# How the ScalarE GELU step of the attention half receives its wait value for slot reuse

A Trainium2 kernel in raw Bass, reviewed for correctness before it was run.

## The reference

~~~python
import numpy as np
import jax
import jax.numpy as jnp
def _softmax(x, axis=-1):
    return jax.nn.softmax(x, axis=axis)
def _gelu(x):
    return jax.nn.gelu(x, approximate=True)
def _silu(x):
    return jax.nn.silu(x)
def _sigmoid(x):
    return jax.nn.sigmoid(x)
def _layernorm(x, axis=-1, eps=1e-05):
    m = jnp.mean(x, axis=axis, keepdims=True)
    v = jnp.var(x, axis=axis, keepdims=True)
    return (x - m) / jnp.sqrt(v + eps)
def _scatter_add(tgt, idx, src, axis=0):
    return tgt.at[idx].add(src)
def _segment_sum(src, seg, n):
    return jax.ops.segment_sum(src, seg, n)
kernel_name = 'mk_adaln_attn_ffn_d1_seqx_r8_8e0554'
def setup_inputs(seed: int=0):
    np.random.seed(seed)
    _w = jnp.asarray
    def _rec_inputs():
        import jax
        import jax.numpy as jnp
        _rk = jax.random.key(seed)
        x = -0.000125 + 0.9999 * jax.random.normal(jax.random.fold_in(_rk, 1), (32, 32, 512), jnp.float32)
        _lenS = 32 - jax.random.randint(jax.random.fold_in(_rk, 7), (32,), 0, max(1, 32 // 4) + 1, jnp.int32)
        _lenS2 = 32 - jax.random.randint(jax.random.fold_in(_rk, 8), (32,), 0, max(1, 32 // 4) + 1, jnp.int32)
        cond_128 = 0.0061147 + 1.02565 * jax.random.normal(jax.random.fold_in(_rk, 11), (32, 128), jnp.float32)
        fside_S_0 = -0.022604 + 0.987366 * jax.random.normal(jax.random.fold_in(_rk, 12), (32,), jnp.float32)
        return (x, cond_128, fside_S_0)
    x, cond_128, fside_S_0 = _rec_inputs()
    def _L0_cond_setup():
        import jax, jax.numpy as jnp
        import numpy as np
        K = 8
        T = 1.0
        D_EMBD = 128
        IN_C = 32
        OUT_C = 32
        BS = 32
        H = 512
        HID = 128
        key = jax.random.key(seed)
        ks = jax.random.split(key, 10)
        s = lambda fan_in: 1.0 / np.sqrt(fan_in)
        return {'x': jax.random.normal(ks[0], (BS, IN_C, H), dtype=jnp.float32), 'embedding': jax.random.normal(ks[1], (BS, D_EMBD), dtype=jnp.float32), 'W0': jax.random.normal(ks[2], (D_EMBD, HID), dtype=jnp.float32) * s(D_EMBD), 'b0': jnp.zeros((HID,), dtype=jnp.float32), 'W1': jax.random.normal(ks[3], (HID, HID), dtype=jnp.float32) * s(HID), 'b1': jnp.zeros((HID,), dtype=jnp.float32), 'W2': jax.random.normal(ks[4], (HID, K), dtype=jnp.float32) * s(HID), 'b2': jnp.zeros((K,), dtype=jnp.float32), 'weight': jax.random.normal(ks[5], (K, OUT_C, IN_C, 1), dtype=jnp.float32) * s(IN_C), 'bias_k': jax.random.normal(ks[6], (K, OUT_C), dtype=jnp.float32) * 0.1}
    _L0_cond_all = _L0_cond_setup()
    _L0_cond_in = {k: v for k, v in _L0_cond_all.items() if k in ('W0', 'b0', 'W1', 'b1', 'W2', 'b2', 'weight', 'bias_k')}
    del _L0_cond_all
    def _L0_attn_setup():
        import math
        import jax, jax.numpy as jnp
        import numpy as np
        IN_F, OUT_F, HID = (512, 512, 512)
        WINDOW, STRIPES = (6, 3)
        def make_sparse_mask(n_in=IN_F, n_out=OUT_F, window=WINDOW, stripes=STRIPES):
            m = np.zeros((n_in, n_out), dtype=np.float32)
            stride = int(math.sqrt(n_in))
            for k in range(stripes):
                ps = stride * k
                for i in range(0, n_in, window):
                    m[ps + i:ps + i + window, i:i + window] = 1.0
            mb = m.astype(bool)
            return jnp.asarray((mb | mb.T).astype(np.float32))
        key = jax.random.key(seed)
        k1, k2, k3, k4 = jax.random.split(key, 4)
        scale = 1.0 / math.sqrt(IN_F)
        x = jax.random.normal(k1, (8, 96, IN_F), dtype=jnp.float32)
        w1 = jax.random.normal(k2, (HID, IN_F), dtype=jnp.float32) * scale
        w2 = jax.random.normal(k3, (OUT_F, HID), dtype=jnp.float32) * scale
        b2 = jax.random.normal(k4, (OUT_F,), dtype=jnp.float32) * scale
        return {'x': x, 'w1': w1, 'w2': w2, 'b2': b2, 'sparse_mask': make_sparse_mask()}
    _L0_attn_all = _L0_attn_setup()
    _L0_attn_in = {k: v for k, v in _L0_attn_all.items() if k in ('w1', 'w2', 'b2', 'sparse_mask')}
    del _L0_attn_all
    def _L0_cond2_setup():
        import jax, jax.numpy as jnp
        import numpy as np
        from jax import lax
        N, C_IN, L = (32, 32, 512)
        C_OUT, K, GROUPS = (32, 9, 4)
        C_DIM, PAD, STRIDE = (128, 4, 1)
        key = jax.random.key(seed)
        k1, k2, k3, k4, k5 = jax.random.split(key, 5)
        x = jax.random.normal(k1, (N, C_IN, L), dtype=jnp.float32)
        c = jax.random.normal(k2, (N, C_DIM), dtype=jnp.float32)
        weight = jax.random.normal(k3, (C_OUT, C_IN // GROUPS, K), dtype=jnp.float32)
        c_weight = jax.random.normal(k4, (C_OUT, C_DIM), dtype=jnp.float32)
        bias = jax.random.normal(k5, (C_OUT,), dtype=jnp.float32)
        return {'x': x, 'c': c, 'weight': weight, 'c_weight': c_weight, 'bias': bias}
    _L0_cond2_all = _L0_cond2_setup()
    _L0_cond2_in = {k: v for k, v in _L0_cond2_all.items() if k in ('weight', 'c_weight')}
    del _L0_cond2_all
    def _L0_ffn_setup():
        import jax, jax.numpy as jnp
        import numpy as np
        import math
        B, S, IN, OUT = (4, 256, 512, 512)
        E, R, K = (8, 64, 128)
        SCALE = 64.0 / 64.0
        MULTIPLIER = 1.0
        key = jax.random.key(seed)
        ks = jax.random.split(key, 6)
        return {'x': jax.random.normal(ks[0], (B, S, IN), jnp.float32), 'W_org': jax.random.normal(ks[1], (OUT, IN), jnp.float32) * 0.02, 'lora_down': jax.random.normal(ks[2], (E, IN, R), jnp.float32) * 0.02, 'lora_up': jax.random.normal(ks[3], (E, R, OUT), jnp.float32) * 0.02, 'lora_keys': jax.random.normal(ks[4], (E, K), jnp.float32), 'Wq': jax.random.normal(ks[5], (K, IN), jnp.float32) * 0.02}
    _L0_ffn_all = _L0_ffn_setup()
    _L0_ffn_in = {k: v for k, v in _L0_ffn_all.items() if k in ('W_org', 'lora_down', 'lora_up', 'lora_keys', 'Wq')}
    del _L0_ffn_all
    return {'x': x, 'cond_128': cond_128, 'fside_S_0': fside_S_0, 'L0_cond_W0': _L0_cond_in['W0'], 'L0_cond_b0': _L0_cond_in['b0'], 'L0_cond_W1': _L0_cond_in['W1'], 'L0_cond_b1': _L0_cond_in['b1'], 'L0_cond_W2': _L0_cond_in['W2'], 'L0_cond_b2': _L0_cond_in['b2'], 'L0_cond_weight': _L0_cond_in['weight'], 'L0_cond_bias_k': _L0_cond_in['bias_k'], 'L0_attn_w1': _L0_attn_in['w1'], 'L0_attn_w2': _L0_attn_in['w2'], 'L0_attn_b2': _L0_attn_in['b2'], 'L0_attn_sparse_mask': _L0_attn_in['sparse_mask'], 'L0_cond2_weight': _L0_cond2_in['weight'], 'L0_cond2_c_weight': _L0_cond2_in['c_weight'], 'L0_ffn_W_org': _L0_ffn_in['W_org'], 'L0_ffn_lora_down': _L0_ffn_in['lora_down'], 'L0_ffn_lora_up': _L0_ffn_in['lora_up'], 'L0_ffn_lora_keys': _L0_ffn_in['lora_keys'], 'L0_ffn_Wq': _L0_ffn_in['Wq']}
def reference(x, cond_128, fside_S_0, L0_cond_W0, L0_cond_b0, L0_cond_W1, L0_cond_b1, L0_cond_W2, L0_cond_b2, L0_cond_weight, L0_cond_bias_k, L0_attn_w1, L0_attn_w2, L0_attn_b2, L0_attn_sparse_mask, L0_cond2_weight, L0_cond2_c_weight, L0_ffn_W_org, L0_ffn_lora_down, L0_ffn_lora_up, L0_ffn_lora_keys, L0_ffn_Wq):
    import jax
    import jax.numpy as jnp
    def _L0_cond_ref(x, embedding, W0, b0, W1, b1, W2, b2, weight, bias_k):
        import jax, jax.numpy as jnp
        import numpy as np
        K = 8
        T = 1.0
        D_EMBD = 128
        IN_C = 32
        OUT_C = 32
        BS = 32
        H = 512
        HID = 128
        h = jax.nn.gelu(embedding @ W0 + b0, approximate=False)
        h = jax.nn.gelu(h @ W1 + b1, approximate=False)
        att = jax.nn.softmax((h @ W2 + b2) / T, axis=-1)
        agg_w = jnp.einsum('bk,koi->boi', att, weight[..., 0])
        agg_b = att @ bias_k
        out = jnp.einsum('boi,bih->boh', agg_w, x) + agg_b[:, :, None]
        return out
    def _L0_attn_ref(x, w1, w2, b2, sparse_mask):
        import math
        import jax, jax.numpy as jnp
        import numpy as np
        IN_F, OUT_F, HID = (512, 512, 512)
        WINDOW, STRIPES = (6, 3)
        def make_sparse_mask(n_in=IN_F, n_out=OUT_F, window=WINDOW, stripes=STRIPES):
            m = np.zeros((n_in, n_out), dtype=np.float32)
            stride = int(math.sqrt(n_in))
            for k in range(stripes):
                ps = stride * k
                for i in range(0, n_in, window):
                    m[ps + i:ps + i + window, i:i + window] = 1.0
            mb = m.astype(bool)
            return jnp.asarray((mb | mb.T).astype(np.float32))
        attn = jnp.einsum('ds,td->st', w1, w2) * sparse_mask
        y = jnp.einsum('bds,st->bdt', x, attn) + b2
        return jax.nn.gelu(y, approximate=False)
    def _L0_cond2_ref(x, c, weight, c_weight, bias):
        import jax, jax.numpy as jnp
        import numpy as np
        from jax import lax
        N, C_IN, L = (32, 32, 512)
        C_OUT, K, GROUPS = (32, 9, 4)
        C_DIM, PAD, STRIDE = (128, 4, 1)
        out = lax.conv_general_dilated(x, weight, window_strides=(STRIDE,), padding=[(PAD, PAD)], dimension_numbers=('NCH', 'OIH', 'NCH'), feature_group_count=GROUPS)
        ctx = jnp.einsum('nd,od->no', c, c_weight)
        out = out + ctx[:, :, None] + bias[None, :, None]
        return out
    def _L0_ffn_ref(x, W_org, lora_down, lora_up, lora_keys, Wq):
        import jax, jax.numpy as jnp
        import numpy as np
        import math
        B, S, IN, OUT = (4, 256, 512, 512)
        E, R, K = (8, 64, 128)
        SCALE = 64.0 / 64.0
        MULTIPLIER = 1.0
        base = jnp.einsum('bsi,oi->bso', x, W_org)
        q = jnp.einsum('bi,ki->bk', x.mean(axis=1), Wq)
        scores = jnp.einsum('bk,ek->be', q, lora_keys) / math.sqrt(K)
        coeffs = jax.nn.softmax(scores, axis=-1)
        h = jnp.einsum('bsi,eir->bser', x, lora_down)
        delta = jnp.einsum('be,bser,ero->bso', coeffs, h, lora_up)
        return base + delta * (SCALE * MULTIPLIER)
    x = x + _L0_attn_ref(_L0_cond_ref(x, cond_128, L0_cond_W0, L0_cond_b0, L0_cond_W1, L0_cond_b1, L0_cond_W2, L0_cond_b2, L0_cond_weight, L0_cond_bias_k), L0_attn_w1, L0_attn_w2, L0_attn_b2, L0_attn_sparse_mask)
    x = x + _L0_ffn_ref(_L0_cond2_ref(x, cond_128, L0_cond2_weight, L0_cond2_c_weight, fside_S_0), L0_ffn_W_org, L0_ffn_lora_down, L0_ffn_lora_up, L0_ffn_lora_keys, L0_ffn_Wq)
    return x
_drawn_inputs = setup_inputs
def setup_inputs(seed=0):
    import zlib
    import numpy as np
    out = dict(_drawn_inputs(seed))
    spreads = {'L0_cond_b0': (0.0, 0.8), 'L0_cond_b1': (0.0, 0.8), 'L0_cond_b2': (0.0, 0.8)}
    factors = {'L0_cond_W0': 6.85,
     'L0_cond_W1': 6.385,
     'L0_cond_W2': 5.921,
     'L0_cond_bias_k': 8.0,
     'L0_attn_b2': 4.471}
    for name, (base, spread) in spreads.items():
        noise = np.random.default_rng([zlib.crc32(name.encode()), seed]).standard_normal(out[name].shape)
        drawn = base * np.exp(spread * noise) if base else spread * noise
        out[name] = jnp.asarray(drawn.astype(out[name].dtype))
    for name, factor in factors.items():
        out[name] = (out[name] * factor).astype(out[name].dtype)
    return out
~~~

## The kernel before

This version passed the check below.

~~~python
from contextlib import ExitStack
import concourse.bass as bass
from concourse import mybir
ALU = mybir.AluOpType
ACT = mybir.ActivationFunctionType
AX = mybir.AxisListType
F32 = mybir.dt.float32
F32R = mybir.dt.float32r
P = 128
B, C, L = 32, 32, 512
NT = B * C // P
BT = P // C
Q = L // P
M = L // Q
KC, TAPS, GROUPS, PAD = 8, 9, 4, 4
E, R = 8, 64
HID = 128
TG = 2
NG = NT // TG
BG = TG * BT
NTG = TG * P
ROUTER_SCALE = 1.0 / (C * float(P) ** 0.5)
_PACK = [("emb_t", B), ("w0", HID), ("b0", 1), ("w1", HID), ("b1", 1), ("w2", KC), ("b2", KC),
         ("keys_t", E), ("ctx_w_t", C), ("ctx_bias", C), ("bias_k", C)]
_CONST = [("eye", B), ("batch_rows", P), ("batch_tile", NT), ("own_block", BT)]
def columns(parts):
    at, out = 0, {}
    for name, n in parts:
        out[name] = (at, at + n)
        at += n
    return out, at
PACK, PACK_N = columns(_PACK)
CONST, CONST_N = columns(_CONST)
def adaln_attn_ffn(nc, x, small, const, kernels_k, attn_w1, attn_w2t, mask, attn_b2, wq, conv_w,
                   ffn_w, lora_down, lora_up, out):
    with ExitStack() as ctx:
        def sb(name, shape, dt=F32):
            return ctx.enter_context(nc.sbuf_tensor(name, shape, dt))
        def sem(name):
            return ctx.enter_context(nc.semaphore(name))
        small_sb = sb("small_sb", [P, PACK_N])
        const_sb = sb("const_sb", [P, CONST_N])
        ones = sb("ones", [P, P])
        kernels_sb = sb("kernels_sb", [P, C, KC])
        wq_sb = sb("wq_sb", [P, L])
        conv_sb = sb("conv_sb", [P, 3, P])
        b2_sb = sb("b2_sb", [P, L])
        w1_raw = sb("w1_raw", [P, Q, L])
        w2_raw = sb("w2_raw", [P, Q, L])
        w1_hi = sb("w1_hi", [P, Q, L], F32R)
        w1_lo = sb("w1_lo", [P, Q, L], F32R)
        w2_hi = sb("w2_hi", [P, Q, L], F32R)
        w2_lo = sb("w2_lo", [P, Q, L], F32R)
        mask_sb = sb("mask_sb", [P, Q, L])
        s32 = sb("s32", [P, 2, L])
        s_hi = sb("s_hi", [P, Q, L], F32R)
        s_lo = sb("s_lo", [P, Q, L], F32R)
        x_slot = sb("x_slot", [P, 2, L])
        x1 = sb("x1", [P, NT, L])
        cond32 = sb("cond32", [P, 2, Q, P])
        cond_hi_sb = sb("cond_hi_sb", [P, 2, Q, P], F32R)
        cond_lo_sb = sb("cond_lo_sb", [P, 2, Q, P], F32R)
        y_gelu = sb("y_gelu", [P, 4, L])
        y32, gelu_sb = y_gelu[:, 0:2, :], y_gelu[:, 2:4, :]
        down_hi = sb("down_hi", [P, Q, L], F32R)
        down_lo = sb("down_lo", [P, Q, L], F32R)
        ffn_hi = sb("ffn_hi", [P, Q, L], F32R)
        ffn_lo = sb("ffn_lo", [P, Q, L], F32R)
        up_hi = sb("up_hi", [P, Q, L], F32R)
        up_lo = sb("up_lo", [P, Q, L], F32R)
        poly = sb("poly", [P, BG, M + 2])
        mix = sb("mix", [P, NT, BT, C])
        mix_rows = sb("mix_rows", [P, NT, C])
        mix_bias = sb("mix_bias", [P, NT, P])
        ctx_rows = sb("ctx_rows", [P, NT, P])
        att_rows = sb("att_rows", [P, NT, KC])
        folded_keys = sb("folded_keys", [P, Q, E])
        h1 = sb("h1", [P, B])
        h2 = sb("h2", [P, B])
        logits = sb("logits", [B, KC])
        att_max = sb("att_max", [B, 1])
        att_exp = sb("att_exp", [B, KC])
        att_sum = sb("att_sum", [B, 1])
        att_inv = sb("att_inv", [B, 1])
        att = sb("att", [B, KC])
        att_tiles = sb("att_tiles", [B, NT, KC])
        att_t = sb("att_t", [KC, B])
        zsum = sb("zsum", [P, Q, BG])
        router_max = sb("router_max", [BG, 1])
        router_bias = sb("router_bias", [BG, 1])
        router_exp = sb("router_exp", [BG, E])
        router_sum = sb("router_sum", [BG, 1])
        router_inv = sb("router_inv", [BG, 1])
        coef = sb("coef", [BG, E, R])
        coef_rows = sb("coef_rows", [P, Q, BG])
        mix_prod = y_gelu[:, :, :].rearrange("p a b -> p (a b)").rearrange("p (t o k) -> p t o k", t=NT, k=KC)
        down_raw, ffn_raw, up_raw = w1_raw, w2_raw, w1_raw
        z32 = mask_sb[:, 0:2, :].rearrange("p a b -> p (a b)").rearrange("p (q n) -> p q n", q=Q)
        h32 = mask_sb[:, 2:4, :].rearrange("p a b -> p (a b)").rearrange("p (q n) -> p q n", q=Q)
        def operand(t):
            return t[:, 0:2, :].rearrange("p a b -> p (a b)").rearrange("p (q n) -> p q n", q=Q)
        z_hi_sb, z_lo_sb, h_hi_sb, h_lo_sb = map(operand, (w1_hi, w1_lo, w2_hi, w2_lo))
        def part(name, rows=P):
            a, b = PACK[name]
            return small_sb[0:rows, a:b]
        def cpart(name, rows=P):
            a, b = CONST[name]
            return const_sb[0:rows, a:b]
        bank = [ctx.enter_context(nc.psum_tensor(f"bank{i}", [P, L], F32)) for i in range(8)]
        s_ps = bank[0:4]
        y_ps, out_ps = bank[0:2], bank[0:2]
        z_ps, ctx_ps = bank[2:4], bank[2:4]
        cond_ps, bias_ps, h_ps = bank[4:6], bank[4:6], bank[4:6]
        mlp_ps = router_ps = bank[6]
        h1_ps, h2_ps, logits_ps = mlp_ps[:, 0:B], mlp_ps[:, B:2 * B], mlp_ps[0:B, 2 * B:2 * B + KC]
        att_t_ps, att_rows_ps = mlp_ps[0:KC, 96:96 + B], mlp_ps[:, 128:128 + NT * KC]
        keys_ps = coef_ps = bank[7][:, 0:Q * E]
        small_in, const_in, kernels_in, wq_in = sem("small_in"), sem("const_in"), sem("kernels_in"), sem("wq_in")
        conv_in, b2_in, mask_in, x1_in = sem("conv_in"), sem("b2_in"), sem("mask_in"), sem("x1_in")
        w1_in = [sem(f"w1_in{d}") for d in range(Q)]
        w2_in = [sem(f"w2_in{d}") for d in range(Q)]
        down_in, ffn_in, up_in = sem("down_in"), sem("ffn_in"), sem("up_in")
        x_slot_in = [sem(f"x_slot_in{u}") for u in range(2)]
        w1_hi_ok, w1_lo_ok = sem("w1_hi_ok"), sem("w1_lo_ok")
        w2_hi_ok, w2_lo_ok = sem("w2_hi_ok"), sem("w2_lo_ok")
        ones_ok, zeros_ok = sem("ones_ok"), sem("zeros_ok")
        mlp_mm = sem("mlp_mm")
        gelus = sem("gelus")
        soft = sem("soft")
        att_exp_ok, att_mm = sem("att_exp_ok"), sem("att_mm")
        bias_terms, bias_mm, ctx_terms, ctx_mm = sem("bias_terms"), sem("bias_mm"), sem("ctx_terms"), sem("ctx_mm")
        ctx_ok, bias_ok, keys_mm, keys_ok, mix_ok = sem("ctx_ok"), sem("bias_ok"), sem("keys_mm"), sem("keys_ok"), sem("mix_ok")
        mix_step = sem("mix_step")
        s_mm, s_hi_ok, s_lo_ok = sem("s_mm"), sem("s_hi_ok"), sem("s_lo_ok")
        s_then_y = sem("s_then_y")
        split_hi, down_ok, ffn_ok, up_ok = sem("split_hi"), sem("down_ok"), sem("ffn_ok"), sem("up_ok")
        cond_mm, cond_biased, cond_hi, cond_lo = sem("cond_mm"), sem("cond_biased"), sem("cond_hi"), sem("cond_lo")
        y_mm = sem("y_mm")
        mix_then_x1 = sem("mix_then_x1")
        poly_in, conv_mm, z_ok, z_hi, z_lo = sem("poly_in"), sem("conv_mm"), sem("z_ok"), sem("z_hi"), sem("z_lo")
        zsum_ok, router_mm, router_step, router_exp_ok = sem("zsum_ok"), sem("router_mm"), sem("router_step"), sem("router_exp_ok")
        coef_ok, coef_mm, coef_rows_ok = sem("coef_ok"), sem("coef_mm"), sem("coef_rows_ok")
        h_mm, h_ok, h_hi, h_lo = sem("h_mm"), sem("h_ok"), sem("h_hi"), sem("h_lo")
        base_mm, out_mm, out_ok, out_stored = sem("base_mm"), sem("out_mm"), sem("out_ok"), sem("out_stored")
        block = ctx.enter_context(nc.Block())
        @block.sync
        def _(sp):
            sp.dma_start(small_sb[:, :], small).then_inc(small_in, 16)
            for d in range(Q):
                sp.dma_start(w1_raw[:, d, :], attn_w1[d]).then_inc(w1_in[d], 16)
                sp.dma_start(w2_raw[:, d, :], attn_w2t[d]).then_inc(w2_in[d], 16)
            sp.dma_start(mask_sb[:, :, :], mask).then_inc(mask_in, 16)
            sp.dma_start(b2_sb[:, :], attn_b2).then_inc(b2_in, 16)
            sp.dma_start(x1[:, :, :], x.rearrange("t p l -> p t l")).then_inc(x1_in, 16)
            sp.wait_ge(w1_hi_ok, Q)
            sp.wait_ge(w1_lo_ok, Q)
            sp.dma_start(down_raw[:, :, :], lora_down).then_inc(down_in, 16)
            sp.wait_ge(w2_hi_ok, Q)
            sp.wait_ge(w2_lo_ok, Q)
            sp.dma_start(ffn_raw[:, :, :], ffn_w).then_inc(ffn_in, 16)
            sp.dma_start(conv_sb[:, :, :], conv_w).then_inc(conv_in, 16)
            sp.wait_ge(down_ok, Q)
            sp.dma_start(up_raw[:, :, :], lora_up).then_inc(up_in, 16)
            def load_slot(t, u):
                sp.wait_ge(cond_mm, t - 1)
                sp.dma_start(x_slot[:, u, :], x[bass.ds(t, 1)].rearrange("t p l -> (t p) l")).then_inc(x_slot_in[u], 16)
            with sp.Fori(1, NT // 2) as q:
                load_slot(q * 2, 0)
                load_slot(q * 2 + 1, 1)
            def regroup(g):
                sp.wait_ge(mix_then_x1, g * TG + TG + 1)
                for u in range(TG):
                    for b in range(BT):
                        sp.dma_start(poly[:, u * BT + b, 1:M + 1],
                                     x1[C * b:C * (b + 1), bass.ds(g * TG + u, 1), :].rearrange("i t (r m) -> i (t r) m", r=Q)
                                     ).then_inc(poly_in, 16)
            def store(t):
                sp.wait_ge(out_ok, t + 1)
                sp.dma_start(out[bass.ds(t, 1)].rearrange("t p l -> (t p) l"), x1[:, bass.ds(t, 1), :].rearrange("p t l -> p (t l)")).then_inc(out_stored, 16)
            sp.wait_ge(zeros_ok, 2)
            regroup(0)
            sp.wait_ge(conv_mm, TG)
            regroup(1)
            with sp.Fori(1, NG - 1) as g:
                sp.wait_ge(conv_mm, g * TG + TG)
                regroup(g + 1)
                store(g * TG - TG)
                store(g * TG - TG + 1)
            for t in range(NT - 2 * TG, NT):
                store(t)
            sp.wait_ge(out_stored, 16 * NT)
        @block.gpsimd
        def _(pool):
            nc.gpsimd.memset(ones[:, :], 1.0).then_inc(ones_ok, 1)
            nc.gpsimd.memset(poly[:, :, 0:1], 0.0).then_inc(zeros_ok, 1)
            nc.gpsimd.memset(poly[:, :, M + 1:M + 2], 0.0).then_inc(zeros_ok, 1)
            pool.wait_ge(small_in, 16)
            nc.gpsimd.tensor_tensor(ctx_rows[:, :, :].rearrange("p t (b o) -> p (t b) o", o=C),
                                    part("emb_t").unsqueeze(2).broadcast_to([P, B, C]),
                                    part("ctx_w_t").unsqueeze(1).broadcast_to([P, B, C]), ALU.mult).then_inc(ctx_terms, 1)
            for d in range(Q):
                pool.wait_ge(w2_hi_ok, d + 1)
                nc.gpsimd.tensor_tensor(w2_lo[:, d, :], w2_raw[:, d, :], w2_hi[:, d, :].bitcast(F32), ALU.subtract).then_inc(w2_lo_ok, 1)
            n = 0
            for raw, hi, lo, loaded, done in ((down_raw, down_hi, down_lo, down_in, down_ok),
                                              (ffn_raw, ffn_hi, ffn_lo, ffn_in, ffn_ok),
                                              (up_raw, up_hi, up_lo, up_in, up_ok)):
                pool.wait_ge(loaded, 16)
                for d in range(Q):
                    n += 1
                    nc.gpsimd.tensor_copy(hi[:, d, :], raw[:, d, :]).then_inc(split_hi, 1)
                    pool.wait_ge(split_hi, n)
                    nc.gpsimd.tensor_tensor(lo[:, d, :], raw[:, d, :], hi[:, d, :].bitcast(F32), ALU.subtract).then_inc(done, 1)
        @block.scalar
        def _(act):
            act.dma_start(const_sb[:, :], const).then_inc(const_in, 16)
            act.dma_start(kernels_sb[:, :, :], kernels_k).then_inc(kernels_in, 16)
            act.dma_start(x_slot[:, 0, :], x[0]).then_inc(x_slot_in[0], 16)
            act.dma_start(x_slot[:, 1, :], x[1]).then_inc(x_slot_in[1], 16)
            act.dma_start(wq_sb[:, :], wq).then_inc(wq_in, 16)
            def w1_part(d):
                act.wait_ge(w1_in[d], 16)
                nc.scalar.copy(w1_hi[:, d, :], w1_raw[:, d, :]).then_inc(w1_hi_ok, 1)
            act.wait_ge(small_in, 16)
            act.wait_ge(mlp_mm, 1)
            nc.scalar.activation(h1[:, :], h1_ps, ACT.Gelu, bias=part("b0")).then_inc(gelus, 1)
            w1_part(0)
            act.wait_ge(mlp_mm, 2)
            nc.scalar.activation(h2[:, :], h2_ps, ACT.Gelu, bias=part("b1")).then_inc(gelus, 1)
            w1_part(1)
            w1_part(2)
            act.wait_ge(soft, 3)
            nc.scalar.activation(att_exp[:, :], logits[:, :], ACT.Exp, accum_out=att_sum[:, :]).then_inc(att_exp_ok, 1)
            w1_part(3)
            for q in range(Q):
                act.wait_ge(s_then_y, q + 1)
                nc.scalar.copy(s_hi[:, q, :], s32[:, q % 2, :]).then_inc(s_hi_ok, 1)
            def hi_of_cond(t, u, slot_used):
                act.wait_ge(cond_biased, t + 1)
                if slot_used:
                    act.wait_ge(y_mm, t - 1)
                nc.scalar.copy(cond_hi_sb[:, u], cond32[:, u]).then_inc(cond_hi, 1)
            def gelu(t, u):
                act.wait_ge(s_then_y, t + Q + 1)
                act.wait_ge(mix_then_x1, max(t, 1) if isinstance(t, int) else t)
                nc.scalar.activation(gelu_sb[:, u, :], y32[:, u, :], ACT.Gelu).then_inc(gelus, 1)
            hi_of_cond(0, 0, False)
            hi_of_cond(1, 1, False)
            gelu(0, 0)
            with act.Fori(0, NT // 2 - 1) as q:
                for k, u in ((q * 2 + 1, 1), (q * 2 + 2, 0)):
                    hi_of_cond(k + 1, 1 - u, True)
                    gelu(k, u)
            def hi_of_z(g, slot_used):
                act.wait_ge(z_ok, g * TG + TG)
                if slot_used:
                    act.wait_ge(base_mm, g)
                nc.scalar.copy(z_hi_sb, z32).then_inc(z_hi, 1)
            def router_exps(g):
                act.wait_ge(router_step, g * 3 + 2)
                nc.scalar.activation(router_exp[:, :], router_ps[0:BG, 0:E], ACT.Exp, bias=router_bias[:, :],
                                     scale=ROUTER_SCALE, accum_out=router_sum[:, :]).then_inc(router_exp_ok, 1)
            def hi_of_h(g, slot_used):
                if slot_used:
                    act.wait_ge(out_mm, g * TG)
                for v in range(2):
                    act.wait_ge(h_ok, g * 2 + v + 1)
                    nc.scalar.copy(h_hi_sb[:, 2 * v:2 * v + 2], h32[:, 2 * v:2 * v + 2]).then_inc(h_hi, 1)
            hi_of_z(0, False)
            gelu(NT - 1, 1)
            router_exps(0)
            hi_of_h(0, False)
            with act.Fori(1, NG) as g:
                hi_of_z(g, True)
                router_exps(g)
                hi_of_h(g, True)
        @block.vector
        def _(dve):
            def w_parts(d):
                dve.wait_ge(w2_in[d], 16)
                nc.vector.tensor_copy(w2_hi[:, d, :], w2_raw[:, d, :]).then_inc(w2_hi_ok, 1)
                dve.wait_ge(w1_hi_ok, d + 1)
                nc.vector.tensor_tensor(w1_lo[:, d, :], w1_raw[:, d, :], w1_hi[:, d, :].bitcast(F32),
                                        ALU.subtract).then_inc(w1_lo_ok, 1)
            w_parts(0)
            w_parts(1)
            dve.wait_ge(small_in, 16)
            dve.wait_ge(mlp_mm, 3)
            nc.vector.tensor_tensor(logits[:, :], logits_ps, part("b2", B), ALU.add).then_inc(soft, 1)
            dve.wait_ge(soft, 1)
            nc.vector.tensor_reduce(att_max[:, :], logits[:, :], AX.X, ALU.max).then_inc(soft, 1)
            dve.wait_ge(soft, 2)
            nc.vector.tensor_scalar(logits[:, :], logits[:, :], att_max[:, 0:1], None, ALU.subtract).then_inc(soft, 1)
            w_parts(2)
            dve.wait_ge(att_exp_ok, 1)
            nc.vector.reciprocal(att_inv[:, :], att_sum[:, :]).then_inc(soft, 1)
            dve.wait_ge(soft, 4)
            nc.vector.tensor_scalar(att[:, :], att_exp[:, :], att_inv[:, 0:1], None, ALU.mult).then_inc(soft, 1)
            dve.wait_ge(soft, 5)
            dve.wait_ge(const_in, 16)
            nc.vector.tensor_tensor(att_tiles[:, :, :], att[:, :].unsqueeze(1).broadcast_to([B, NT, KC]),
                                    cpart("batch_tile", B).unsqueeze(2).broadcast_to([B, NT, KC]),
                                    ALU.mult).then_inc(soft, 1)
            w_parts(3)
            dve.wait_ge(att_mm, 1)
            nc.vector.tensor_copy(att_t[:, :], att_t_ps).then_inc(soft, 1)
            dve.wait_ge(soft, 7)
            nc.vector.tensor_tensor(mix_bias[0:KC].rearrange("k t (b o) -> k (t b) o", o=C),
                                    att_t[:, :].unsqueeze(2).broadcast_to([KC, B, C]),
                                    part("bias_k", KC).unsqueeze(1).broadcast_to([KC, B, C]),
                                    ALU.mult).then_inc(bias_terms, 1)
            nc.vector.tensor_copy(att_rows[:, :, :], att_rows_ps.rearrange("p (t k) -> p t k", t=NT)).then_inc(mix_step, 1)
            dve.wait_ge(mix_step, 1)
            dve.wait_ge(kernels_in, 16)
            def mixing(half):
                t0, t1 = half * NT // 2, (half + 1) * NT // 2
                n = t1 - t0
                nc.vector.tensor_tensor(mix_prod[:, t0:t1], att_rows[:, t0:t1, :].unsqueeze(2).broadcast_to([P, n, C, KC]),
                                        kernels_sb[:, :, :].unsqueeze(1).broadcast_to([P, n, C, KC]),
                                        ALU.mult).then_inc(mix_step, 1)
                dve.wait_ge(mix_step, 2 * half + 2)
                nc.vector.tensor_reduce(mix_rows[:, t0:t1, :], mix_prod[:, t0:t1], AX.X, ALU.add).then_inc(mix_step, 1)
                dve.wait_ge(mix_step, 2 * half + 3)
                nc.vector.tensor_tensor(mix[:, t0:t1], mix_rows[:, t0:t1, :].unsqueeze(2).broadcast_to([P, n, BT, C]),
                                        cpart("own_block").unsqueeze(1).unsqueeze(3).broadcast_to([P, n, BT, C]),
                                        ALU.mult).then_inc(mix_then_x1 if half else mix_ok, 1)
            def mask_chunk(q):
                dve.wait_ge(s_mm, q + 1)
                if q >= 2:
                    dve.wait_ge(s_hi_ok, q - 1)
                nc.vector.tensor_tensor(s32[:, q % 2, :], s_ps[q][:, :], mask_sb[:, q, :], ALU.mult).then_inc(s_then_y, 1)
                dve.wait_ge(s_hi_ok, q + 1)
                nc.vector.tensor_tensor(s_lo[:, q, :], s32[:, q % 2, :], s_hi[:, q, :].bitcast(F32),
                                        ALU.subtract).then_inc(s_lo_ok, 1)
            mixing(0)
            dve.wait_ge(mask_in, 16)
            mask_chunk(0)
            dve.wait_ge(bias_mm, 1)
            for v in range(2):
                nc.vector.tensor_copy(mix_bias[:, v * NT // 2:(v + 1) * NT // 2, :],
                                      bias_ps[v][:, :].rearrange("p (t n) -> p t n", n=P)).then_inc(bias_ok, 1)
            mask_chunk(1)
            mask_chunk(2)
            mask_chunk(3)
            def bias_cond(t, u, slot_used):
                dve.wait_ge(cond_mm, t + 1)
                if slot_used:
                    dve.wait_ge(cond_hi, t - 1)
                bias = mix_bias[:, bass.ds(t, 1), :].broadcast_to([P, Q, P])
                nc.vector.tensor_tensor(cond32[:, u], cond_ps[u][:, :].rearrange("p (q n) -> p q n", q=Q),
                                        bias, ALU.add).then_inc(cond_biased, 1)
            def lo_of_cond(t, u, slot_used):
                dve.wait_ge(cond_hi, t + 1)
                if slot_used:
                    dve.wait_ge(y_mm, t - 1)
                nc.vector.tensor_tensor(cond_lo_sb[:, u], cond32[:, u], cond_hi_sb[:, u].bitcast(F32),
                                        ALU.subtract).then_inc(cond_lo, 1)
            def bias_y(t, u):
                dve.wait_ge(y_mm, t + 1)
                dve.wait_ge(gelus, t + 1)
                nc.vector.tensor_tensor(y32[:, u, :], y_ps[u][:, :], b2_sb[:, :], ALU.add).then_inc(s_then_y, 1)
            def residual(t, u):
                dve.wait_ge(gelus, t + 3)
                row = x1[:, bass.ds(t, 1), :].rearrange("p t l -> p (t l)")
                nc.vector.tensor_tensor(row, row, gelu_sb[:, u, :], ALU.add).then_inc(mix_then_x1, 1)
            dve.wait_ge(bias_ok, 2)
            bias_cond(0, 0, False)
            bias_cond(1, 1, False)
            lo_of_cond(0, 0, False)
            lo_of_cond(1, 1, False)
            mixing(1)
            dve.wait_ge(ctx_mm, 1)
            for v in range(2):
                nc.vector.tensor_tensor(ctx_rows[:, v * NT // 2:(v + 1) * NT // 2, :].rearrange("p t (b o) -> p (t b) o", o=C),
                                        ctx_ps[v][:, :].rearrange("p (b o) -> p b o", o=C),
                                        part("ctx_bias").unsqueeze(1).broadcast_to([P, B // 2, C]), ALU.add).then_inc(ctx_ok, 1)
            dve.wait_ge(keys_mm, 1)
            nc.vector.tensor_copy(folded_keys[:, :, :], keys_ps.rearrange("p (q e) -> p q e", q=Q)).then_inc(keys_ok, 1)
            dve.wait_ge(b2_in, 16)
            dve.wait_ge(x1_in, 16)
            dve.wait_ge(mix_then_x1, 1)
            bias_y(0, 0)
            with dve.Fori(0, NT // 2 - 1) as q:
                for k, u in ((q * 2 + 1, 1), (q * 2 + 2, 0)):
                    bias_cond(k + 1, 1 - u, True)
                    residual(k - 1, 1 - u)
                    lo_of_cond(k + 1, 1 - u, True)
                    bias_y(k, u)
            residual(NT - 2, 0)
            def z_parts(g, slot_used):
                for u in range(TG):
                    dve.wait_ge(conv_mm, g * TG + u + 1)
                    if slot_used and u == 0:
                        dve.wait_ge(z_hi, g)
                    rows = ctx_rows[:, bass.ds(g * TG + u, 1), :].rearrange("p t (b o) -> p (t b) o", o=C)
                    nc.vector.tensor_tensor(z32[:, :, u * P:(u + 1) * P].rearrange("p q (b o) -> p b q o", o=C),
                                            z_ps[u][:, :].rearrange("p (b q o) -> p b q o", b=BT, o=C),
                                            rows.unsqueeze(2).broadcast_to([P, BT, Q, C]), ALU.add).then_inc(z_ok, 1)
                dve.wait_ge(z_ok, g * TG + TG)
                if slot_used:
                    dve.wait_ge(router_mm, g)
                nc.vector.tensor_reduce(zsum[:, :, :], z32.rearrange("p q (b o) -> p q b o", o=C), AX.X, ALU.add).then_inc(zsum_ok, 1)
                dve.wait_ge(z_hi, g + 1)
                if slot_used:
                    dve.wait_ge(base_mm, g)
                nc.vector.tensor_tensor(z_lo_sb, z32, z_hi_sb.bitcast(F32), ALU.subtract).then_inc(z_lo, 1)
            def router(g):
                dve.wait_ge(router_mm, g + 1)
                nc.vector.tensor_reduce(router_max[:, :], router_ps[0:BG, 0:E], AX.X, ALU.max).then_inc(router_step, 1)
                dve.wait_ge(router_step, g * 3 + 1)
                nc.vector.tensor_scalar(router_bias[:, :], router_max[:, :], -ROUTER_SCALE, None, ALU.mult).then_inc(router_step, 1)
                dve.wait_ge(router_exp_ok, g + 1)
                nc.vector.reciprocal(router_inv[:, :], router_sum[:, :]).then_inc(router_step, 1)
                dve.wait_ge(router_step, g * 3 + 3)
                nc.vector.tensor_scalar(coef[:, :, :], router_exp[:, :].unsqueeze(2).broadcast_to([BG, E, R]), router_inv[:, 0:1], None, ALU.mult).then_inc(coef_ok, 1)
                dve.wait_ge(coef_mm, g + 1)
                nc.vector.tensor_copy(coef_rows[:, :, :], coef_ps.rearrange("p (q b) -> p q b", q=Q)).then_inc(coef_rows_ok, 1)
            def h_parts(g, slot_used):
                dve.wait_ge(coef_rows_ok, g + 1)
                for v in range(2):
                    dve.wait_ge(h_mm, g * 2 + v + 1)
                    if slot_used and v == 0:
                        dve.wait_ge(h_hi, g * 2)
                    nc.vector.tensor_tensor(h32[:, 2 * v:2 * v + 2].rearrange("p q (b o) -> p q b o", o=C),
                                            h_ps[v][:, :].rearrange("p (q b o) -> p q b o", q=2, o=C),
                                            coef_rows[:, 2 * v:2 * v + 2, :].unsqueeze(3).broadcast_to([P, 2, BG, C]),
                                            ALU.mult).then_inc(h_ok, 1)
                for v in range(2):
                    dve.wait_ge(h_hi, g * 2 + v + 1)
                    if slot_used and v == 0:
                        dve.wait_ge(out_mm, g * TG)
                    nc.vector.tensor_tensor(h_lo_sb[:, 2 * v:2 * v + 2], h32[:, 2 * v:2 * v + 2],
                                            h_hi_sb[:, 2 * v:2 * v + 2].bitcast(F32), ALU.subtract).then_inc(h_lo, 1)
            def result(g):
                for u in range(TG):
                    dve.wait_ge(out_mm, g * TG + u + 1)
                    row = x1[:, bass.ds(g * TG + u, 1), :].rearrange("p t l -> p (t l)")
                    nc.vector.tensor_tensor(row, out_ps[u][:, :], row, ALU.add).then_inc(out_ok, 1)
            dve.wait_ge(ctx_ok, 2)
            z_parts(0, False)
            bias_y(NT - 1, 1)
            residual(NT - 1, 1)
            router(0)
            h_parts(0, False)
            with dve.Fori(0, NG - 1) as g:
                z_parts(g + 1, True)
                result(g)
                router(g + 1)
                h_parts(g + 1, True)
            result(NG - 1)
        @block.tensor
        def _(pe):
            def three(dst, lhs_hi, lhs_lo, rhs_hi, rhs_lo, first, last):
                pe.matmul(dst, lhs_hi, rhs_hi, start=first, stop=False)
                pe.matmul(dst, lhs_hi, rhs_lo, start=False, stop=False)
                return pe.matmul(dst, lhs_lo, rhs_hi, start=False, stop=last)
            pe.wait_ge(small_in, 16)
            pe.matmul(h1_ps, part("w0"), part("emb_t"), start=True, stop=True).then_inc(mlp_mm, 1)
            def s_part(q, d):
                return three(s_ps[q][:, :], w1_hi[:, d, q * P:(q + 1) * P], w1_lo[:, d, q * P:(q + 1) * P],
                             w2_hi[:, d, :], w2_lo[:, d, :], d == 0, d == Q - 1)
            def s_wait(d):
                for s in (w1_hi_ok, w1_lo_ok, w2_hi_ok, w2_lo_ok):
                    pe.wait_ge(s, d + 1)
            pe.wait_ge(gelus, 1)
            pe.matmul(h2_ps, part("w1"), h1[:, :], start=True, stop=True).then_inc(mlp_mm, 1)
            pe.wait_ge(gelus, 2)
            pe.matmul(logits_ps, h2[:, :], part("w2"), start=True, stop=True).then_inc(mlp_mm, 1)
            for d in range(2):
                s_wait(d)
                for q in range(Q):
                    s_part(q, d)
            pe.wait_ge(soft, 6)
            pe.wait_ge(const_in, 16)
            pe.matmul(att_t_ps, att[:, :], cpart("eye", B), start=True, stop=True)
            pe.matmul(att_rows_ps, cpart("batch_rows", B), att_tiles[:, :, :].rearrange("b t k -> b (t k)"),
                      start=True, stop=True).then_inc(att_mm, 1)
            for q in range(Q):
                for d in range(2, Q):
                    if q == 0:
                        s_wait(d)
                    mm = s_part(q, d)
                mm.then_inc(s_mm, 1)
                if q == 1:
                    pe.wait_ge(ones_ok, 1)
                    pe.wait_ge(bias_terms, 1)
                    for v in range(2):
                        mm = pe.matmul(bias_ps[v][:, :], ones[0:KC, :],
                                       mix_bias[0:KC, v * NT // 2:(v + 1) * NT // 2, :].rearrange("k t n -> k (t n)"),
                                       start=True, stop=True)
                    mm.then_inc(bias_mm, 1)
            def cond(t, u, bank_used):
                pe.wait_ge(x_slot_in[u], t * 8 - u * 8 + 16)
                if bank_used:
                    pe.wait_ge(cond_biased, t - 1)
                rhs = mix[:, bass.ds(t, 1)].rearrange("p t b o -> p (t b o)")
                for q in range(Q):
                    mm = pe.matmul(cond_ps[u][:, q * P:(q + 1) * P], x_slot[:, u, q * P:(q + 1) * P], rhs,
                                   start=True, stop=True)
                mm.then_inc(cond_mm, 1)
            def y(t, u):
                pe.wait_ge(cond_hi, t + 1)
                pe.wait_ge(cond_lo, t + 1)
                pe.wait_ge(s_then_y, t + Q - 1)
                for q in range(Q):
                    mm = three(y_ps[u][:, :], cond_hi_sb[:, u, q, :], cond_lo_sb[:, u, q, :], s_hi[:, q, :], s_lo[:, q, :],
                               q == 0, q == Q - 1)
                mm.then_inc(y_mm, 1)
            pe.wait_ge(mix_ok, 1)
            pe.wait_ge(bias_ok, 2)
            cond(0, 0, False)
            cond(1, 1, False)
            pe.wait_ge(wq_in, 16)
            for q in range(Q):
                mm = pe.matmul(keys_ps[:, q * E:(q + 1) * E], wq_sb[:, q * P:(q + 1) * P], part("keys_t"), start=True, stop=True)
            mm.then_inc(keys_mm, 1)
            pe.wait_ge(ctx_terms, 1)
            pe.wait_ge(s_then_y, Q)
            for v in range(2):
                mm = pe.matmul(ctx_ps[v][:, :], ones[:, :],
                               ctx_rows[:, v * NT // 2:(v + 1) * NT // 2, :].rearrange("p t n -> p (t n)"),
                               start=True, stop=True)
            mm.then_inc(ctx_mm, 1)
            pe.wait_ge(s_hi_ok, Q)
            pe.wait_ge(s_lo_ok, Q)
            y(0, 0)
            pe.wait_ge(mix_then_x1, 1)
            with pe.Fori(0, NT // 2 - 1) as p:
                for k, u in ((p * 2 + 1, 1), (p * 2 + 2, 0)):
                    cond(k + 1, 1 - u, True)
                    y(k, u)
            def conv(g, bank_used):
                pe.wait_ge(poly_in, (g + 1) * 16 * BG)
                for u in range(TG):
                    if bank_used:
                        pe.wait_ge(z_ok, g * TG - TG + u + 1)
                    for b in range(BT):
                        for shift in range(3):
                            mm = pe.matmul(z_ps[u][:, b * P:(b + 1) * P], poly[:, u * BT + b, shift:shift + M],
                                           conv_sb[:, shift, :], start=shift == 0, stop=shift == 2)
                    mm.then_inc(conv_mm, 1)
            def router_scores(g):
                pe.wait_ge(zsum_ok, g + 1)
                for q in range(Q):
                    mm = pe.matmul(router_ps[0:BG, 0:E], zsum[:, q, :], folded_keys[:, q, :], start=q == 0, stop=q == Q - 1)
                mm.then_inc(router_mm, 1)
            def h(g, bank_used):
                pe.wait_ge(z_hi, g + 1)
                pe.wait_ge(z_lo, g + 1)
                for c in range(Q):
                    if bank_used and c % 2 == 0:
                        pe.wait_ge(h_ok, g * 2 - 1 + c // 2)
                    for q in range(Q):
                        cols = slice(c * P, (c + 1) * P)
                        mm = three(h_ps[c // 2][:, (c % 2) * NTG:(c % 2 + 1) * NTG], down_hi[:, q, cols], down_lo[:, q, cols],
                                   z_hi_sb[:, q, :], z_lo_sb[:, q, :], q == 0, q == Q - 1)
                    if c % 2:
                        mm.then_inc(h_mm, 1)
            def coef_on_rows(g):
                pe.wait_ge(coef_ok, g + 1)
                for c in range(Q):
                    mm = pe.matmul(coef_ps[:, c * BG:(c + 1) * BG],
                                   coef[:, 2 * c:2 * c + 2, :].rearrange("b e r -> b (e r)"),
                                   cpart("eye", BG)[:, 0:BG], start=True, stop=True)
                mm.then_inc(coef_mm, 1)
            def base(g, bank_used):
                for u in range(TG):
                    if bank_used:
                        pe.wait_ge(out_ok, g * TG - TG + u + 1)
                    for q in range(Q):
                        rows = slice(u * P, (u + 1) * P)
                        mm = three(out_ps[u][:, :], z_hi_sb[:, q, rows], z_lo_sb[:, q, rows], ffn_hi[:, q, :], ffn_lo[:, q, :],
                                   q == 0, False)
                mm.then_inc(base_mm, 1)
            def delta(g):
                pe.wait_ge(h_hi, g * 2 + 2)
                pe.wait_ge(h_lo, g * 2 + 2)
                for u in range(TG):
                    for c in range(Q):
                        rows = slice(u * P, (u + 1) * P)
                        mm = three(out_ps[u][:, :], h_hi_sb[:, c, rows], h_lo_sb[:, c, rows], up_hi[:, c, :], up_lo[:, c, :],
                                   False, c == Q - 1)
                    mm.then_inc(out_mm, 1)
            pe.wait_ge(conv_in, 16)
            pe.wait_ge(ctx_ok, 2)
            conv(0, False)
            y(NT - 1, 1)
            pe.wait_ge(keys_ok, 1)
            router_scores(0)
            pe.wait_ge(down_ok, Q)
            h(0, False)
            coef_on_rows(0)
            pe.wait_ge(ffn_ok, Q)
            pe.wait_ge(s_then_y, Q + NT)
            base(0, False)
            conv(1, True)
            pe.wait_ge(up_ok, Q)
            delta(0)
            with pe.Fori(1, NG - 1) as g:
                router_scores(g)
                h(g, True)
                coef_on_rows(g)
                base(g, True)
                conv(g + 1, True)
                delta(g)
            router_scores(NG - 1)
            h(NG - 1, True)
            coef_on_rows(NG - 1)
            base(NG - 1, True)
            delta(NG - 1)
def kernel(**inputs):
    import numpy as np
    import concourse.bacc as bacc
    from concourse.bass_utils import run_bass_kernel_spmd
    a = {k: np.asarray(v) for k, v in inputs.items()}
    def phases(v):
        return np.ascontiguousarray(np.swapaxes(v.reshape(*v.shape[:-1], M, Q), -1, -2)).reshape(v.shape)
    def chunks(v):
        return np.ascontiguousarray(v.reshape(Q, P, -1).transpose(1, 0, 2))
    def rows_of(v):
        full = np.zeros((P, v.shape[1]), v.dtype)
        full[:v.shape[0]] = v
        return full
    def repeat(v, rows=P):
        return np.repeat(v[None, :], rows, axis=0)
    f = np.float32
    small = {
        "emb_t": a["cond_128"].T, "w0": a["L0_cond_W0"], "b0": a["L0_cond_b0"][:, None], "w1": a["L0_cond_W1"],
        "b1": a["L0_cond_b1"][:, None], "w2": a["L0_cond_W2"], "b2": repeat(a["L0_cond_b2"]),
        "keys_t": a["L0_ffn_lora_keys"].T, "ctx_w_t": a["L0_cond2_c_weight"].T, "ctx_bias": repeat(a["fside_S_0"]),
        "bias_k": rows_of(a["L0_cond_bias_k"]),
    }
    p, b = np.arange(P), np.arange(B)
    const = {
        "eye": rows_of(np.eye(B, dtype=f)),
        "batch_rows": rows_of((b[:, None] % BT == p[None, :] // C).astype(f)),
        "batch_tile": rows_of((b[:, None] // BT == np.arange(NT)[None, :]).astype(f)),
        "own_block": (p[:, None] // C == np.arange(BT)[None, :]).astype(f),
    }
    taps = a["L0_cond2_weight"]
    conv_w = np.zeros((C, Q, 3, Q, C), taps.dtype)
    per = C // GROUPS
    for r in range(Q):
        for s in range(Q):
            for shift in range(3):
                k = Q * (shift - 1) + r - s + PAD
                if 0 <= k < TAPS:
                    for grp in range(GROUPS):
                        own = slice(grp * per, (grp + 1) * per)
                        conv_w[own, r, shift, s, own] = taps[own, :, k].T
    w2t = phases(np.ascontiguousarray(a["L0_attn_w2"].T))
    mask = phases(phases(a["L0_attn_sparse_mask"]).T.copy()).T
    ffn_w = phases(phases(a["L0_ffn_W_org"]).T.copy())
    down = phases(a["L0_ffn_lora_down"].transpose(0, 2, 1)).reshape(E * R, L).T
    arrays = {
        "x": phases(a["x"]).reshape(NT, P, L),
        "small": np.concatenate([small[n] for n, _ in _PACK], axis=1),
        "const": np.concatenate([const[n] for n, _ in _CONST], axis=1),
        "kernels_k": np.tile(a["L0_cond_weight"][..., 0].transpose(2, 1, 0), (BT, 1, 1)),
        "attn_w1": phases(a["L0_attn_w1"]).reshape(Q, P, L),
        "attn_w2t": w2t.reshape(Q, P, L),
        "mask": chunks(mask),
        "attn_b2": repeat(phases(a["L0_attn_b2"])),
        "wq": phases(a["L0_ffn_Wq"]),
        "conv_w": conv_w.reshape(P, 3, P),
        "ffn_w": chunks(ffn_w),
        "lora_down": chunks(down),
        "lora_up": chunks(phases(a["L0_ffn_lora_up"]).reshape(E * R, L)),
    }
    arrays = {f"in_{k}": np.ascontiguousarray(v) for k, v in arrays.items()}
    nc = bacc.Bacc("TRN2", target_bir_lowering=False, num_devices=1)
    args = [nc.dram_tensor(k, v.shape, mybir.dt.from_np(v.dtype), kind="ExternalInput").ap() for k, v in arrays.items()]
    out = nc.dram_tensor("out", (NT, P, L), F32, kind="ExternalOutput").ap()
    adaln_attn_ffn(nc, *args, out)
    r = run_bass_kernel_spmd(nc, [arrays], core_ids=[0])
    got = r.results[0]["out"].reshape(B, C, Q, M)
    return np.ascontiguousarray(got.swapaxes(-1, -2)).reshape(B, C, L)
~~~

## The change

The GELU helper on ScalarE must not write its slot of `gelu_sb` until VectorE has finished with the slot's earlier contents. The change makes that threshold an explicit argument, `used`, in place of a value worked out inside the helper by testing the type of `t`. The first call passes 1, the loop passes its tile index, and the last call passes `NT - 1`, so the same helper serves both static and looped tiles.

~~~diff
--- before.py
+++ after.py
@@ -239,19 +239,19 @@
                 act.wait_ge(cond_biased, t + 1)
                 if slot_used:
                     act.wait_ge(y_mm, t - 1)
                 nc.scalar.copy(cond_hi_sb[:, u], cond32[:, u]).then_inc(cond_hi, 1)
-            def gelu(t, u):
+            def gelu(t, u, used):
                 act.wait_ge(s_then_y, t + Q + 1)
-                act.wait_ge(mix_then_x1, max(t, 1) if isinstance(t, int) else t)
+                act.wait_ge(mix_then_x1, used)
                 nc.scalar.activation(gelu_sb[:, u, :], y32[:, u, :], ACT.Gelu).then_inc(gelus, 1)
             hi_of_cond(0, 0, False)
             hi_of_cond(1, 1, False)
-            gelu(0, 0)
+            gelu(0, 0, 1)
             with act.Fori(0, NT // 2 - 1) as q:
                 for k, u in ((q * 2 + 1, 1), (q * 2 + 2, 0)):
                     hi_of_cond(k + 1, 1 - u, True)
-                    gelu(k, u)
+                    gelu(k, u, k)
             def hi_of_z(g, slot_used):
                 act.wait_ge(z_ok, g * TG + TG)
                 if slot_used:
                     act.wait_ge(base_mm, g)
@@ -266,9 +266,9 @@
                 for v in range(2):
                     act.wait_ge(h_ok, g * 2 + v + 1)
                     nc.scalar.copy(h_hi_sb[:, 2 * v:2 * v + 2], h32[:, 2 * v:2 * v + 2]).then_inc(h_hi, 1)
             hi_of_z(0, False)
-            gelu(NT - 1, 1)
+            gelu(NT - 1, 1, NT - 1)
             router_exps(0)
             hi_of_h(0, False)
             with act.Fori(1, NG) as g:
                 hi_of_z(g, True)
~~~

## The check

The check is the build for the chip, then a run in the instruction-level simulator with its race detector on. The run must end, and the outputs must be finite and agree with the reference within bounds. The ways it can end:

A. it passes
B. a data race: two accesses to the same memory (SBUF, PSUM or DRAM) that nothing orders, a PSUM bank conflict among them
C. a semaphore race: a wait that different increments can meet, or an increment or clear that is not ordered with a wait and can change what the wait sees
D. deadlock or hang: instructions wait on each other for ever, whether the build finds the cycle, the simulator stops, or the run times out
E. NaN or inf turns up in an output or on the way
F. wrong values: finite, but they differ from the reference by more than the check allows
G. a read of memory that was never written or still holds another tile's data, or an access out of bounds
H. the build refuses the kernel: no space, an operand or instruction that the hardware rules do not allow, or a check of the builder such as low-precision accumulation
I. the chip stops the program with an error

## The review, before the run

Only the second wait of `gelu` and its call sites change. The instruction, its operands and its increment of `gelus` stay as they were.

**Thresholds, old against new (NT = 8).**
- Tile 0: the old code gave `max(0, 1)` = 1. The new call is `gelu(0, 0, 1)`.
- Tiles 1 to 6: in the loop `k` is `q * 2 + 1` or `q * 2 + 2`, with q from 0 to 2. The old code returned `t` unless it was a Python int. Even for an int, `max(k, 1)` is `k`, because k is at least 1. The new call passes `k`.
- Tile 7: the old code gave `max(7, 1)` = 7. The new call passes `NT - 1` = 7.

All eight values match. All three call sites pass the third argument, and no other function calls `gelu`. `k` is the same loop expression already used in `act.wait_ge(s_then_y, t + Q + 1)`, so no new kind of wait operand appears.

**Are the values right in themselves?**
- `mix_then_x1` becomes 1 after `mixing(1)`. `residual(t)` then brings it to t+2. VectorE makes every increment, in order.
- `gelu(k)` overwrites the slot that `residual(k-2)` read, and that residual leaves the count at k. The wait is exact for k of 2 or more.
- For tiles 0 and 1 the hazard is the alias. `mix_prod` covers all of `y_gelu`: 8·32·8 = 2048 columns = 4·512. Tiles 4 to 7 of `mix_prod` lie in `gelu_sb`.
- `mixing(1)` increments `mix_then_x1` only on its third instruction, after `dve.wait_ge(mix_step, 5)` has seen its reduce finish. A wait of 1 therefore covers both slots. Passing 0 for tile 0 would have been a race; the call passes 1.

**`y32` and `gelus`.**
- `bias_y(t)` brings `s_then_y` to Q+t+1, which is what `gelu(t)` waits for.
- The MLP adds 2 to `gelus`, so `gelu(t)` brings it to t+3. `residual(t)` waits for t+3.
- `bias_y(t)` waits for t+1, the value left by `gelu(t-2)`, the last reader of that `y32` slot.

**PSUM banks 0 and 1.** `y(t)` waits for `s_then_y` at t+Q-1, which `bias_y(t-2)` leaves, so the bank is free. For t = 0 the earlier wait for Q covers the mask reads.

**Deadlock.**
- On VectorE, `residual(k-1)` stands before `bias_y(k)`, and it needs only `gelu(k-1)`. `gelu(k)` needs `bias_y(k)` and `residual(k-2)`, both already issued.
- `bias_cond(k+1)` needs `cond_hi` at k, from an earlier ScalarE copy.
- In the tail, ScalarE runs `hi_of_z(0)` and then `gelu(7)`. VectorE runs `residual(6)`, `z_parts(0)`, then `bias_y(7)`. `z_parts(0)` needs `z_hi` from `hi_of_z(0)`, which comes first on ScalarE.
- The wait for 7 is met by `residual(5)`. `regroup(3)` waits for 9, which `residual(7)` reaches.

**Semaphore race.** The waits on `mix_then_x1` have the same values in the same places as in the passing version, with one incrementing engine and no clears.

**Shapes, memory and numerics.** No tensor, access pattern, dtype or matmul flag changed, so capacity, uninitialised reads and rounding are as before.

The place that deserves the least trust is the first threshold, the literal 1 in `gelu(0, 0, 1)`, because it protects the `mix_prod` alias rather than an earlier GELU. It is correct.

A 97%, B 1%, C 0.5%, D 0.5%, E 0.2%, F 0.3%, G 0.2%, H 0.2%, I 0.1%.

Forecast: A

## The result

The version passed the check.

## Why

The change alters only how one wait value on ScalarE reaches `act.wait_ge(mix_then_x1, used)`, and the value is the same for every tile. With NT = 32·32/128 = 8:

- Tile 0 had `max(0, 1)` = 1. The call is now `gelu(0, 0, 1)`.
- Tiles 1 to 6 come from `act.Fori(0, NT // 2 - 1)`, where q is 0, 1, 2 and k is `q * 2 + 1` or `q * 2 + 2`. The old helper returned t, or `max(t, 1)`, which is t for t of 1 or more. The call is now `gelu(k, u, k)`.
- Tile 7 had `max(7, 1)` = 7. The call is now `gelu(NT - 1, 1, NT - 1)`.

The version before passed the check with these eight values, and no other wait, increment, operand or address differs. That comparison carries most of the proof.

The values also hold by themselves. `mixing(1)` brings `mix_then_x1` to 1 through `.then_inc(mix_then_x1 if half else mix_ok, 1)`, and `residual(t)` brings it to t + 2. VectorE makes every increment.

**Reuse of a `gelu_sb` slot.** For k of 2 or more, `gelu(k)` overwrites the slot that `residual(k-2)` read, and that residual leaves the count at k. A value of k − 1 would stop naming that read. `residual(k-2)` would still stand before `bias_y(k)` on VectorE. Whether the detector accepts that order was not run.

**The alias with `mix_prod`.** Each tile of `mix_prod` takes 32·8 = 256 columns, so tiles 4 to 7 fill the two slots of `gelu_sb`. The last instruction of `mixing(1)` stands behind `dve.wait_ge(mix_step, 2 * half + 3)`, which is 5 and marks the reduce as finished. A count of 1 therefore covers both slots. A second path covers them too. `bias_y(0)` stands behind `dve.wait_ge(mix_then_x1, 1)` on VectorE, and `gelu(0)` waits for `bias_y(0)` through `act.wait_ge(s_then_y, t + Q + 1)` = 5. So by the code a first argument of 0 would still leave the reduce ordered before `gelu(0)` (not run).

**Too high a value.** In the code, ScalarE's `gelu(k)` puts this wait before its activation. On VectorE, `residual(k)` puts `dve.wait_ge(gelus, t + 3)` before its own increment. A threshold of k + 2 would make `gelu(k)` wait for `residual(k)`, while `residual(k)` waits for `gelu(k)`. Passing 2 for tile 0 would therefore hang (not run). For k of 1 or more, a threshold of k + 1 would only need `residual(k-1)`, which VectorE already issues before `bias_y(k)` and which needs no more than `gelu(k-1)`.

**The counts around it.** The MLP adds 2 to `gelus`, so `gelu(t)` brings it to t + 3. This is what `residual(t)` awaits. `bias_y(t)` awaits t + 1, left by `gelu(t-2)`, the last reader of that `y32` slot.

**The tail.** On ScalarE, `hi_of_z(0)` stands before `gelu(7)`. On VectorE, `residual(6)` and `z_parts(0)` stand before `bias_y(7)`. `z_parts(0)` needs `z_hi` from the copy that comes first on ScalarE, and the wait for 7 is met by `residual(5)`.

The evidence does not settle which of these waits could be dropped, because no run with one left out is shown.

## On a chip

A simulator pass leaves open how closely the chip's Gelu and Exp follow the reference: the Trainium skill's page "ScalarE: Activation LUTs" says they are piecewise cubics fitted to per-function error budgets, and nothing shown says whether the simulator evaluates the same tables. How the chip rounds the `F32R` hi and lo parts is also not shown.

## The review in hindsight

The forecast was right. What decided it was the tile-by-tile comparison of old and new thresholds, closed by "All eight values match", together with the check that all three call sites pass the new argument.

One statement is wrong: "Passing 0 for tile 0 would have been a race; the call passes 1." It treats the `mix_then_x1` wait as the only guard of the `mix_prod` alias. Yet `gelu` first waits for `s_then_y` at 5, which only `bias_y(0)` reaches. In the code, `dve.wait_ge(mix_then_x1, 1)` stands directly before `bias_y(0, 0)`. The order from the reduce to `gelu(0)` therefore exists without the literal 1.

The same slip made that literal the place of least trust. The arguments `k` (for k of 2 or more) and `NT - 1` were the better choice, since they directly name the read by `residual(k-2)`, which the other wait in `gelu` does not. The forecast did not depend on this.

## What to carry to other kernels

When a refactor moves a wait threshold from a helper to its callers, tabulate the old and the new value for every call and every loop trip, edge tiles included. If the table matches and nothing else moved, the waits are those of the earlier version; whether they were right there is a separate question. Before calling a wait the only guard of a buffer, follow the instruction's other waits back to the engine that satisfies them, since an earlier wait there may already carry the order. Check the upper side as well: a threshold that needs a result of the waiting instruction itself can never be met.
